# A change to a kernel

A Trainium2 kernel in raw Bass. Each change is traced through the code before it is run; then its result is given, and at the end why.

## The inputs

From the reference program:

~~~python
kernel_name = 'mk_prb_d1_jaxref_r4_58ec1c'
~~~

The reference program's inputs, by name, type and shape:

~~~text
L0_attn_inputs_q: float32 [16, 512, 256]
L0_attn_Wq: float32 [256, 256]
L0_attn_bq: float32 [256]
L0_attn_Wk: float32 [256, 256]
L0_attn_bk: float32 [256]
L0_attn_Wv: float32 [256, 256]
L0_attn_bv: float32 [256]
L0_attn_Wo: float32 [256, 256]
L0_attn_bo: float32 [256]
L0_ffn_w_in: float32 [1024, 256]
L0_ffn_w_out: float32 [256, 512]
L0_ffn_w1: float32 [1024, 256]
L0_ffn_w2: float32 [8, 256, 512]
L0_ffn_wg: float32 [2, 256]
L0_ffn_we: float32 [8, 256]
L0_ffn_gb: float32 [2]
L0_ffn_eb: float32 [8]
~~~

## The kernel

This version passes the check below. Parts that the changes do not touch are left out, as marked.

~~~python
import numpy as np
import concourse.bass as bass
from concourse import mybir
from contextlib import ExitStack
def layer_program(nc, x, w_k, w_v, w_q, w_o, w_in, w_out, w_exp, w_rt, b_q, b_kl, b_vo,
                  c_stay, c_round, out):
    f32, f32r, bf16, i32 = mybir.dt.float32, mybir.dt.float32r, mybir.dt.bfloat16, mybir.dt.int32
    ALU = mybir.AluOpType
    ACT = mybir.ActivationFunctionType
    AX = mybir.AxisListType.X
    P = 128
    B, S, D = 16, 512, 256
    N = B * S
    TB = S // P
    DC = D // P
    HC = 4
    E = 8
# ... lines 18 to 22 left out
    NT = NH * TB
# ... lines 24 to 29 left out
    H1 = 512
    W1 = 2 * 1024
    UNIT = E * HC * D // B
    KS = 7
# ... lines 34 to 39 stand in the diff
            return ctx.enter_context(nc.sbuf_tensor(name, shape, dt))
        def sem(name):
            return ctx.enter_context(nc.semaphore(name))
        def pair(name, shape):
            return sb(name + "_hi", shape, f32r), sb(name + "_lo", shape, f32r)
        KL = D + 10
        wkv_hi, wkv_lo = pair("wkv", [P, DC, KL + D])
        wq_hi, wq_lo = pair("wq", [P, DC, D])
        win_hi, win_lo = pair("win", [P, DC, 1024])
        wout_hi, wout_lo = pair("wout", [P, HC, D])
        wexp_hi, wexp_lo = pair("wexp", [P, W1 + B * UNIT])
        wo = sb("wo", [P, DC, D], f32)
        wstage = sb("wstage", [P, 1024], f32)
        xt = sb("xt", [P, TB, D], f32)
        res = sb("res", [P, TB, D], f32)
        xn = xt
        xnT_hi, xnT_lo = pair("xnT", [P, DC, S])
        kb = sb("kb", [P, TB, D], f32)
        expt = sb("expt", [P, 2, 512], f32)
        relut = sb("relut", [P, 2, 512], f32)
        phik = sb("phik", [P, TB, D], f32)
        v = sb("v", [P, TB, DC, P + 1], f32)
        qn = kb[:, :, :].rearrange("p t n -> p (t n)").rearrange("p (c s) -> p c s", c=DC)
        phiq = sb("phiq", [P, DC, S], f32)
        qn_hi, qn_lo = pair("qn", [P, DC, S])
        gated = sb("gated", [P, 2, S], f32)
        h_hi, h_lo = pair("h", [P, HC, S])
        m_hi, m_lo = pair("m", [P, DC, D])
        NROW = 16 + 4 * NSLOT
        stay = sb("stay", [P, 2 * P + DC * 32 + NROW + 11], f32)
        ident = stay[:, 0:P]
# ... lines 71 to 84 left out
        bvo = sb("bvo", [P, 2 * D], f32)
        bv, bo = bvo[:, 0:D].rearrange("p (c n) -> p c n", c=DC), bvo[:, D:2 * D]
# ... lines 87 to 93 left out
        kvm = relut[:, 0, 0:DC * P].rearrange("p (c n) -> p c n", c=DC)
        kvT = relut[:, 1, 0:DC * P].rearrange("p (c n) -> p c n", c=DC)
# ... lines 96 to 116 left out
        fill = wexp_hi[:, W1 + B * UNIT - 4 * CAP // P:].bitcast(i32).rearrange("p (n w) -> p n w", w=4)
# ... lines 118 to 124 left out
        ends = wstage[0:1, 4 * NT:4 * NT + NSLOT].bitcast(i32)
        zeros = wstage[:, 512:1024]
        tab = wstage[:, 0:4 * NT].bitcast(i32).rearrange("p (n w) -> p n w", w=4)
        cur = sb("cur", [P, 2, TB, 4], i32)
# ... lines 129 to 134 stand in the diff
        rh_hi = [xnT_hi[:, n, :].rearrange("p (j k) -> p j k", j=HC) for n in range(2)] + [h_hi[:, n, :].rearrange("p (j k) -> p j k", j=HC) for n in range(2)]
        rh_lo = [xnT_lo[:, n, :].rearrange("p (j k) -> p j k", j=HC) for n in range(2)] + [h_lo[:, n, :].rearrange("p (j k) -> p j k", j=HC) for n in range(2)]
        ring = [res[:, t, :] for t in range(TB)] + [relut[:, t // 2, (t % 2) * D:(t % 2 + 1) * D] for t in range(TB)]
        pair_mask = crow[:, 0:16]
# ... lines 139 to 148 left out
        bank = [ctx.enter_context(nc.psum_tensor(f"bank{i}", [P, 512], f32)) for i in range(8)]
# ... lines 150 to 169 left out
        t_done = sem("t_done")
# ... lines 171 to 173 left out
        hid_done = sem("hid_done")
        rh_done = sem("rh_done")
        acc_done = sem("acc_done")
        rt_done = sem("rt_done")
        nb_done = sem("nb_done")
        m_done = sem("m_done")
        y_done = sem("y_done")
        info_done = sem("info_done")
        thi = sem("thi")
# ... lines 183 to 187 left out
        sil_rdy = sem("sil_rdy")
        rsil_rdy = sem("rsil_rdy")
        hhi_rdy = sem("hhi_rdy")
        qhi_rdy = sem("qhi_rdy")
# ... lines 192 to 197 stand in the diff
        phiq_rdy = sem("phiq_rdy")
        lg_rdy = sem("lg_rdy")
        oh_rdy = sem("oh_rdy")
        gate_rdy = sem("gate_rdy")
        rg_rdy = sem("rg_rdy")
        kvm_rdy = sem("kvm_rdy")
# ... lines 204 to 207 left out
        qn_rdy = sem("qn_rdy")
        qlo_rdy = sem("qlo_rdy")
        mlo_rdy = sem("mlo_rdy")
        base_rdy = sem("base_rdy")
# ... lines 212 to 220 left out
        res_rdy = sem("res_rdy")
        hlo_rdy = sem("hlo_rdy")
        row_st = sem("row_st")
        hs_st = sem("hs_st")
# ... lines 225 to 236 left out
        def wait(e, s, n):
            if not isinstance(n, int) or n > 0:
                e.wait_ge(s, n)
        def wait_apart(e, s, n):
            wait(e, s, n)
            if not isinstance(n, int):
                e.sem_inc(passed, 1)
# ... lines 244 to 246 left out
        def first_row(b):
            return isinstance(b, int) and b == 0
# ... lines 249 to 257 left out
        stage_kv = [
            (by_chunk(flat(kb)[:, 0:DC * D], D), w_k, wkv_hi[:, :, 0:D], wkv_lo[:, :, 0:D]),
            (wrt_f, w_rt, wkv_hi[:, :, D:KL], wkv_lo[:, :, D:KL]),
            (by_chunk(flat(kb)[:, DC * D:2 * DC * D], D), w_v, wkv_hi[:, :, KL:KL + D], wkv_lo[:, :, KL:KL + D]),
        ]
        stage_q = [(by_chunk(expt[:, 0, :], D), w_q, wq_hi[:, :, :], wq_lo[:, :, :])]
        stage_in = [
            (flat(res), w_in[:, 0, :], win_hi[:, 0, :], win_lo[:, 0, :]),
            (flat(phiq), w_in[:, 1, :], win_hi[:, 1, :], win_lo[:, 1, :]),
# ... lines 267 to 270 left out
        stage_out = [(by_chunk(wstage[:, :], D), w_out, wout_hi[:, :, :], wout_lo[:, :, :])]
        def out_rows(b):
            return out[bass.ds(b * S, S), :].rearrange("(t p) d -> p t d", p=P)
# ... lines 274 to 279 left out
        def pieces(e, at, t, first):
            for i in range(first, first + 2):
                e.dma_start(hb[t][32 * i:32 * i + 32, :].rearrange("p (b f) -> p b f", b=TB),
                            h_d[bass.ds(at, P), i * P:(i + 1) * P].rearrange("(b p) f -> p b f", b=TB)).then_inc(h_ld[t], 16)
        @block.sync
        def _(sp):
            sp.dma_start(xt[:, :, :], x[0, :, :].rearrange("(t p) d -> p t d", p=P)).then_inc(x_ld, 16)
            def loads(done, pairs, stage):
                for to, of in [(buf, of) for buf, of, _, _ in stage] + pairs:
                    sp.dma_start(to, of).then_inc(done, 16)
# ... lines 290 to 293 left out
            loads(out_w_ld, [(bvo[:, :], b_vo), (wo[:, :, :], w_o)], [])
            sp.wait_ge(fill_set, 2)
            for c in range(NCLS):
                sp.dma_start(tab_d[c * CAP:(c + 1) * CAP, :].rearrange("(p n) w -> p n w", p=P), fill[:, :, :]).then_inc(fill_st, 16)
# ... lines 298 to 304 stand in the diff
                else:
                    wait_apart(sp, base_rdy, DC * b)
                    sp.dma_start(out_rows(b - 1), res[:, :, :]).then_inc(base_st, 16)
                    wait_apart(sp, base_st, 16 * b)
                sp.dma_start(res[:, :, :], x_rows(b)).then_inc(r_ld, 16)
                if first_row(b):
                    sp.wait_ge(w1_split, 1)
                    loads(out_w_ld, [], stage_out)
                    sp.wait_ge(ffn_split, 3)
# ... lines 314 to 319 stand in the diff
            for n in range(NCLS + 1):
                if n < NCLS:
                    g, k = divmod(n, NCLS // 2)
                    j, i = PAIRS[k]
                    end = sp.value_load(ends[0:1, 16 * g + 4 * j + i:16 * g + 4 * j + i + 1], min_val=0, max_val=SENT)
# ... lines 325 to 327 left out
                sp.dma_start(h_d[tail, :], zeros).then_inc(zero_st, 16)
            sp.wait_ge(wexp_split, B)
            sp.wait_ge(infoi_rdy, 1)
            sp.wait_ge(zero_st, 16 * (NCLS + 1))
# ... lines 332 to 338 stand in the diff
                for t in range(TB):
                    at = rows_at[t]
                    if first_row(q) and t == 2:
                        sp.wait_ge(qlo_rdy, DC * B)
                    wait_apart(sp, tr_done, TB * q + t - 3)
                    pieces(sp, at, t, 0)
                    sp.dma_start(tab[:, bass.ds(q * TB + t, 1), :].rearrange("p t w -> p (t w)"),
                                 tab_d[bass.ds(at, P), :]).then_inc(tab_ld, 16)
            tiles_in(0)
            sp.wait_ge(base_rdy, DC * B)
            sp.dma_start(out_rows(B - 1), res[:, :, :]).then_inc(base_st, 16)
            with sp.Fori(1, NH) as q:
# ... lines 351 to 361 stand in the diff
            def hidden(j, banks):
                for half in range(2):
                    lo = half * 512 + j * P
                    for c in range(DC):
                        mm = mm3(pe, bank[banks[half]][:, :], win_hi[:, c, lo:lo + P], win_lo[:, c, lo:lo + P],
                                 xnT_hi[:, c, :], xnT_lo[:, c, :], c == 0, c == DC - 1)
                mm.then_inc(hid_done, 1)
            def routed(t, banks):
                for half in range(2):
                    for c in range(DC):
                        mm = mm3(pe, bank[banks[half]][:, :], xnT_hi[:, c, t * P:(t + 1) * P], xnT_lo[:, c, t * P:(t + 1) * P],
                                 w1_hi[:, c, half * H1:(half + 1) * H1], w1_lo[:, c, half * H1:(half + 1) * H1], c == 0, c == DC - 1)
                mm.then_inc(rh_done, 1)
            def batch(b, last):
                for t in range(TB):
                    if t == 0:
                        wait(pe, rg_rdy, TB * b)
                    x_hi, x_lo = xnT_hi[:, :, t * P:(t + 1) * P], xnT_lo[:, :, t * P:(t + 1) * P]
                    for c in range(DC):
                        if t == 0:
                            pe.wait_ge(tlo, DC * b + c + 1)
                        mm = mm3(pe, bank[t][:, 0:KL], x_hi[:, c, :], x_lo[:, c, :],
                                 wkv_hi[:, c, 0:KL], wkv_lo[:, c, 0:KL], c == 0, c == DC - 1)
                    mm.then_inc(k_done, 1)
                    if t == 2:
                        pe.wait_ge(kb_rdy, TB * b + 1)
                    for c in range(DC):
                        mm = mm3(pe, bank[7 if t < 2 else 0][:, (t % 2) * D:(t % 2 + 1) * D], x_hi[:, c, :], x_lo[:, c, :],
                                 wkv_hi[:, c, KL:KL + D], wkv_lo[:, c, KL:KL + D], t % 2 == 0 and c == 0, c == DC - 1, True)
                    if t % 2 == 1:
                        mm.then_inc(v_done, 1)
                if first_row(b):
                    pe.wait_ge(w_split, 2)
                for o in range(DC):
                    if o == 1:
                        wait(pe, base_rdy, DC * b - 1)
                    for c in range(DC):
                        mm = mm3(pe, bank[4 + o][:, :], wq_hi[:, c, o * P:(o + 1) * P], wq_lo[:, c, o * P:(o + 1) * P],
                                 xnT_hi[:, c, :], xnT_lo[:, c, :], c == 0, c == DC - 1)
                    mm.then_inc(q_done, 1)
                if first_row(b):
                    pe.wait_ge(ffn_split, 2)
                    pe.wait_ge(const_set, 1)
                wait(pe, base_rdy, DC * b)
# ... lines 406 to 409 left out
                for c in range(DC):
                    for t in range(TB):
                        mm = pe.matmul(bank[2][:, c * (P + 1):(c + 1) * (P + 1)], phik[:, t, c * P:(c + 1) * P], v[:, t, c, :],
                                       start=(c == 0 and t == 0), stop=(t == TB - 1), skip_group_check=True)
                mm.then_inc(acc_done, 1)
# ... lines 415 to 420 left out
                W = NSLOT
                pe.matmul(bank[5][:, 256:256 + TB * W], triones[:, 0, :], oh[:, :, :].rearrange("p t c -> p (t c)"),
                          start=True, stop=False, skip_group_check=True)
                for n in range(TB, 0, -1):
                    o = 256 + (TB + 1 - n) * W
                    mm = pe.matmul(bank[5][:, o:o + n * W], triones[:, 1, :], oh[:, 0:n, :].rearrange("p t c -> p (t c)"),
                                   start=False, stop=(n == 1), skip_group_check=True)
                mm.then_inc(rt_done, 1)
                pe.wait_ge(phiq_rdy, DC * (b + 1))
                pe.wait_ge(kstep, KS * b + 2)
                pe.wait_ge(gate_rdy, HC * b + 1)
                for c in range(DC):
                    for t in range(TB):
                        mm = pe.matmul(bank[6][32 * t:32 * t + 32, 0:P], khead[:, c, :], phiq[:, c, t * P:(t + 1) * P],
                                       start=(c == 0), stop=(c == DC - 1))
                mm.then_inc(nb_done, 1)
                pe.wait_ge(gate_rdy, HC * b + 2)
# ... lines 438 to 440 left out
                if first_row(b):
                    pe.wait_ge(out_w_ld, 16 * 3)
                pe.wait_ge(kvT_rdy, b + 1)
                for c in range(DC):
                    mm = pe.matmul(bank[4][:, c * D:(c + 1) * D], kvT[:, c, :], wo[:, c, :], start=True, stop=True)
                mm.then_inc(m_done, 1)
# ... lines 447 to 449 left out
                for c in range(DC):
                    mm = pe.matmul(bank[(6, 2)[c]][:, :], spread[:, c, :], qn_hi[:, 1, :], start=True, stop=True)
                    mm.then_inc(nb_done, 1)
                pe.wait_ge(rg_rdy, TB * b + 3)
                hidden(2, (3, 7))
                if last:
                    pe.wait_ge(info_rdy, 1)
                    pe.wait_ge(rank_rd, B)
                    for n in range(3):
                        mm = pe.matmul(bank[5][0:1, n * NT:(n + 1) * NT], info[0:NT, n:n + 1], ident[0:NT, 0:NT],
                                       start=True, stop=True)
# ... lines 461 to 470 stand in the diff
                if first_row(b):
                    pe.wait_ge(ffn_split, 3)
                if last:
                    pe.wait_ge(infoi_rdy, 1)
                for js in ((0, 1), (2,)):
                    pe.wait_ge(hlo_rdy, HC * b + js[-1] + 1)
                    for t in range(TB):
# ... lines 478 to 483 stand in the diff
                    for c in range(DC):
                        mm3(pe, y(t), qn_hi[:, c, t * P:(t + 1) * P], qn_lo[:, c, t * P:(t + 1) * P],
                            m_hi[:, c, :], m_lo[:, c, :], False, False, True)
                    mm = mm3(pe, y(t), h_hi[:, 3, t * P:(t + 1) * P], h_lo[:, 3, t * P:(t + 1) * P],
                             wout_hi[:, 3, :], wout_lo[:, 3, :], False, True, True)
# ... lines 489 to 495 stand in the diff
            pe.wait_ge(infoi_rdy, 1)
            pe.wait_ge(rsil_rdy, TB * B)
            pe.wait_ge(rg_rdy, TB * B)
            expert_regs = [nc.alloc_registers(f"expert{n}", [mybir.EngineType.PE]) for n in range(2 * GT)]
            def experts_in(q, half):
                nc.regs_load(expert_regs[2 * TB * half:2 * TB * (half + 1)],
                             experts_i[:, bass.ds(q * TB, TB), :].rearrange("p t n -> p (t n)"))
            def group(g, last):
                tiles = LAST_TILES if last else GT
                for t in range(tiles):
                    at = [nc.snap(r, [mybir.EngineType.PE], min_val=0, max_val=(E - 1) * HC * D)
                          for r in expert_regs[2 * t:2 * t + 2]]
                    wait(pe, ysum, GT * g + t - 7)
                    if first_row(g) and t in (5, 6):
                        pe.wait_ge(base_rdy, DC * B - 6 + t)
                    pe.wait_ge(tlo2, GT * g + t + 1)
                    for n in range(2):
                        for j in range(HC):
                            off = at[n] + (W1 + j * D)
                            mm = mm3(pe, bank[t][:, n * D:(n + 1) * D], rh_hi[t % TB][:, j, :], rh_lo[t % TB][:, j, :],
                                     wexp_hi[:, bass.ds(off, D)], wexp_lo[:, bass.ds(off, D)],
                                     n == 0 and j == 0, j == HC - 1, True)
                        if n == 0 and t % TB == 0 and not last:
                            experts_in(2 * g + t // TB + 1, 1 - t // TB)
                    mm.then_inc(sw_done, 1)
            experts_in(0, 0)
            rounds(pe, group, NG)
        @block.scalar
        def _(act):
# ... lines 525 to 536 stand in the diff
                act.activation(gated[:, j % 2, :], bank[gate_bank][:, :], ACT.Silu).then_inc(sil_rdy, 1)
            def high(b, j):
                act.wait_ge(gate_rdy, HC * b + j + 1)
                act.copy(h_hi[:, j, :], gated[:, j % 2, :]).then_inc(hhi_rdy, 1)
            def routed_silu(b, t, gate_bank):
                act.wait_ge(rh_done, TB * b + t + 1)
                act.activation(hs[t], bank[gate_bank][:, :], ACT.Silu).then_inc(rsil_rdy, 1)
            def batch(b, last):
                if first_row(b):
                    act.wait_ge(w_split, 2)
                    act.wait_ge(const_set, 1)
                for i in range(2):
                    act.wait_ge(v_done, 2 * b + i + 1)
                    wait(act, acc_done, b)
                    act.copy(v[:, 2 * i:2 * i + 2, :, 0:P],
                             bank[7 if i == 0 else 0][:, :].rearrange("p (t c n) -> p t c n", t=2, c=DC)).then_inc(v_rdy, 1)
                    act.wait_ge(kb_rdy, TB * b + 2 * i + 2)
                    wait(act, hs_st, 16 * TB * b)
# ... lines 555 to 560 left out
                for o in range(DC):
                    act.wait_ge(q_done, DC * b + o + 1)
                    act.wait_ge(phik_rdy, 2 * b + o + 1)
                    act.activation(expt[:, o, :], bank[4 + o][:, :], ACT.Relu, bias=nbq[:, o:o + 1], scale=-1.0).then_inc(neg_rdy, 1)
                    act.activation(relut[:, o, :], bank[4 + o][:, :], ACT.Relu, bias=bq[:, o:o + 1])
                    act.wait_ge(neg_rdy, 4 * b + o + 3)
                    act.activation(expt[:, o, :], expt[:, o, :], ACT.Exp, scale=-1.0).then_inc(eq_rdy, 1)
                wait(act, y_done, DC * b)
                if first_row(b):
# ... lines 570 to 580 left out
                act.copy(m_hi[:, :, :].rearrange("p c n -> p (c n)"), bank[4][:, :]).then_inc(mhi_rdy, 1)
                routed_silu(b, 3, 0)
                for c in range(DC):
                    act.wait_ge(qn_rdy, DC * b + c + 1)
                    act.copy(qn_hi[:, c, :], qn[:, c, :]).then_inc(qhi_rdy, 1)
# ... lines 586 to 588 left out
                high(b, 3)
                if not last:
                    t_high(b + 1)
            act.wait_ge(kv_w_ld, 16 * 4)
# ... lines 593 to 599 stand in the diff
            high_parts(stage_w1[:1])
            rounds(act, batch, B)
            def high_tile(t, g):
                act.wait_ge(tr_done, GT * g + t + 1)
                wait(act, sw_done, GT * g + t - 3)
                act.copy(rh_hi[t % TB], hT[t % 2]).then_inc(thi2, 1)
            def group(g, last):
                tiles = LAST_TILES if last else GT
                if not last:
                    rows_at = rows_of(mybir.EngineType.Activation, g * GT + TB, GT)
                for t in range(tiles):
                    if not first_row(g) or t > 0:
                        if first_row(g) and t == 2:
                            act.wait_ge(y_done, DC * B)
                        high_tile(t, g)
                    if not last:
                        pieces(act, rows_at[t], t % TB, 2)
# ... lines 617 to 623 stand in the diff
            act.wait_ge(hid_done, HC * B)
            act.wait_ge(rh_done, TB * B)
            high_tile(0, 0)
            act.wait_ge(qlo_rdy, DC * B)
# ... lines 628 to 631 left out
        def _(dve):
# ... lines 633 to 641 left out
            def norm(b):
                dve.wait_ge(x_ld, 16 * (b + 1))
                for t in range(TB):
                    ins = dve.bn_stats(stats[:, t, :], xt[:, t, :])
                link(ins)
                if not isinstance(b, int):
                    dve.sem_inc(passed, 1)
                for t in range(TB):
                    ins = dve.bn_aggr(mv[:, t, :], stats[:, t, :])
                link(ins)
                dve.tensor_scalar(var[:, :], mv[:, :, 1], EPS_LN, None, ALU.add).then_inc(var_rdy, 1)
            def normalise(b):
                dve.wait_ge(rstd_rdy, b + 1)
# ... lines 655 to 664 stand in the diff
                link(dve.tensor_reduce(lmax[:, :, 1:3], lg[:, :, 2:10].rearrange("p t (g e) -> p t g e", g=2), AX, ALU.max))
                dve.tensor_tensor(lg[:, :, 0:2], lg[:, :, 0:2], lmax[:, :, 0:1].broadcast_to([P, TB, 2]), ALU.subtract)
                l8 = lg[:, :, 2:10].rearrange("p t (g e) -> p t g e", g=2)
                dve.tensor_tensor(l8, l8, lmax[:, :, 1:3].unsqueeze(3).broadcast_to([P, TB, 2, 4]), ALU.subtract).then_inc(lg_rdy, 1)
            wj = w4[:, :, :].unsqueeze(3).broadcast_to([P, TB, 4, 4])
            wi = w4[:, :, :].unsqueeze(2).broadcast_to([P, TB, 4, 4])
            def probabilities(b):
                dve.wait_ge(ex_rdy, b + 1)
                dve.tensor_tensor(gsum[:, :], ex[:, :, 0], ex[:, :, 1], ALU.add)
                link(dve.tensor_tensor(gg[:, :, 1], ex[:, :, 1], ex[:, :, 0], ALU.is_gt))
                link(dve.tensor_scalar(gg[:, :, 0], gg[:, :, 1], -1.0, 1.0, ALU.mult, ALU.add))
                g4 = gg[:, :, :].unsqueeze(3).broadcast_to([P, TB, 2, 4])
                link(dve.tensor_tensor(exs[:, :, :, :], ex[:, :, 2:10].rearrange("p t (g e) -> p t g e", g=2), g4, ALU.mult))
                link(dve.tensor_tensor(w4[:, :, :], exs[:, :, 0, :], exs[:, :, 1, :], ALU.add))
                link(dve.tensor_reduce(esum[:, :], w4[:, :, :], AX, ALU.add))
# ... lines 680 to 682 left out
            def best_two(b):
# ... lines 684 to 687 left out
                link(dve.tensor_tensor(cmp[:, :, :, :], cmp[:, :, :, :], cmq[:, :, :, :], ALU.add))
                link(dve.tensor_reduce(win[:, :, :], cmp[:, :, :, :], AX, ALU.add))
# ... lines 690 to 697 left out
            rank_bank = bank[5][:, 256:256 + 5 * NSLOT].rearrange("p (t c) -> p t c", c=NSLOT)
            def ranks_in(b):
                dve.wait_ge(rt_done, b + 1)
                dve.tensor_tensor(rank[:, :, :], rank_bank, run[:, :].unsqueeze(1).broadcast_to([P, TB + 1, NSLOT]),
                                  ALU.add).then_inc(rank_rd, 1)
            def table_rows(b):
                wait(dve, row_st, 16 * TB * b)
                wait(dve, hs_st, 16 * TB * b)
# ... lines 706 to 711 left out
                link(dve.tensor_reduce(wts[:, :, 1], q, AX, ALU.add))
                dve.tensor_reduce(pos[:, :], rank[:, 0:TB, :], AX, ALU.add)
# ... lines 714 to 717 left out
                link(dve.tensor_reduce(wts[:, :, 2], q, AX, ALU.add))
                dve.tensor_scalar(tok[:, :], tok[:, :], float(S), None, ALU.add).then_inc(row_rdy, 1)
            def gate(b, j, up_bank):
                dve.wait_ge(sil_rdy, HC * b + j + 1)
                dve.tensor_tensor(gated[:, j % 2, :], gated[:, j % 2, :], bank[up_bank][:, :], ALU.mult).then_inc(gate_rdy, 1)
            def routed_gate(b, t, up_bank):
                dve.wait_ge(rsil_rdy, TB * b + t + 1)
                dve.tensor_tensor(hs[t], hs[t], bank[up_bank][:, :], ALU.mult).then_inc(rg_rdy, 1)
            def batch(b, last):
                start(LN_LINKS + PER * b)
                def k_in(t):
                    dve.wait_ge(k_done, TB * b + t + 1)
                    dve.tensor_tensor(kb[:, t, :], bank[t][:, 0:D], bk, ALU.add)
                    dve.tensor_tensor(lg[:, t, :], bank[t][:, D:KL], brt, ALU.add).then_inc(kb_rdy, 1)
                def phi_k(i):
                    dve.wait_ge(ek_rdy, 2 * b + i + 1)
                    wait(dve, acc_done, b)
                    wait(dve, hs_st, 16 * TB * b)
# ... lines 736 to 743 stand in the diff
                probabilities(b)
                wait(dve, rt_done, b)
                best_two(b)
                if first_row(b):
                    dve.wait_ge(ffn_split, 2)
                for o in range(DC):
                    dve.wait_ge(eq_rdy, DC * b + o + 1)
                    wait(dve, nb_done, 3 * (b - 1) + 1)
                    dve.tensor_tensor(phiq[:, o, :], expt[:, o, :], relut[:, o, :], ALU.add).then_inc(phiq_rdy, 1)
                acc = bank[2][:, 0:DC * (P + 1)].rearrange("p (c n) -> p c n", c=DC)
                if first_row(b):
# ... lines 755 to 762 left out
                for c in range(DC):
                    ins = dve.scalar_tensor_tensor(kvm[:, c, :], bv[:, c, :], ksum[:, c:c + 1], acc[:, c, 0:P],
                                                   ALU.mult, ALU.add)
                ins.then_inc(kstep, 1)
                dve.wait_ge(kstep, KS * b + 3)
# ... lines 768 to 781 stand in the diff
                dve.wait_ge(kstep, KS * b + 4)
                dve.reciprocal(rn, rn).then_inc(kstep, 1)
                dve.wait_ge(kstep, KS * b + 5)
                dve.tensor_copy(rhigh.bitcast(f32r), rn).then_inc(kstep, 1)
                dve.wait_ge(kstep, KS * b + 6)
                dve.scalar_tensor_tensor(rn, rhigh, low_row, rn, ALU.mult, ALU.add).then_inc(kstep, 1)
                dve.wait_ge(kstep, KS * b + 7)
                dve.tensor_tensor(rdiag, rn.unsqueeze(1).broadcast_to([P, TB, P]),
# ... lines 790 to 797 stand in the diff
                dve.tensor_tensor(m_lo[:, :, :].rearrange(mflat), bank[4][:, :], m_hi[:, :, :].rearrange(mflat).bitcast(f32),
                                  ALU.subtract).then_inc(mlo_rdy, 1)
                routed_gate(b, 3, 1)
# ... lines 801 to 808 stand in the diff
                    dve.tensor_tensor(qn_lo[:, c, :], qn[:, c, :], qn_hi[:, c, :].bitcast(f32), ALU.subtract).then_inc(qlo_rdy, 1)
                if last:
# ... lines 811 to 829 stand in the diff
                def step(ins):
                    ins.then_inc(t_link, 1)
                    steps[0] += 1
                    dve.wait_ge(t_link, steps[0])
                step(dve.scalar_tensor_tensor(cnt_i[:, :], run[:, :], float(P - 1), slot_row, ALU.add, ALU.subtract))
# ... lines 835 to 838 left out
                while k < NSLOT:
                    step(dve.tensor_tensor(sums[:, 1 - a, NSLOT:], sums[:, a, NSLOT:],
                                           sums[:, a, NSLOT - k:2 * NSLOT - k], ALU.add))
# ... lines 842 to 847 left out
                step(dve.scalar_tensor_tensor(memt[:, 2, :], first, -float(P), slot_rel, ALU.mult, ALU.add))
                step(dve.scalar_tensor_tensor(memt[:, 2, :], memt[:, 2, :], part128, memb[:, :], ALU.add, ALU.mult))
                step(dve.tensor_reduce(info[:, 0:3], memt, AX, ALU.add))
                dve.tensor_scalar(info[:, 2:3], info[:, 2:3], float(SENT), None, ALU.add).then_inc(info_rdy, 1)
            def low_parts(stage, n):
                for buf, _, hi, lo in stage:
                    n += 1
                    dve.wait_ge(w_round, n)
                    ins = dve.tensor_tensor(lo, buf, hi.bitcast(f32), ALU.subtract)
                ins.then_inc(w_split, 1)
            def transposed(t, g):
                dve.wait_ge(h_ld[t % TB], 64 * (2 * g + t // TB + 1))
                wait(dve, tlo2, GT * g + t - 1)
                dve.transpose(hT[t % 2].rearrange("p j (b k) -> p b j k", b=TB),
                              hb[t % TB].rearrange("p (b j k) -> p b j k", b=TB, j=HC)).then_inc(tr_done, 1)
            def low(t, g):
                dve.wait_ge(thi2, GT * g + t + 1)
                dve.tensor_tensor(rh_lo[t % TB], hT[t % 2], rh_hi[t % TB].bitcast(f32), ALU.subtract).then_inc(tlo2, 1)
            dve.memset(triones[:, 1, :], 1.0)
            dve.memset(v[:, :, :, P:P + 1], 1.0)
            start(0)
# ... lines 869 to 875 stand in the diff
            dve.tensor_scalar(nbq[:, :], bq[:, :], -1.0, None, ALU.mult)
            dve.tensor_copy(triones[:, 0, :], tri_f)
            dve.tensor_copy(spread[:, :, :], spread_f)
# ... lines 879 to 882 left out
            rounds(dve, batch, B)
            def add(t, g, n):
                wts = cur[:, t // TB, t % TB, :].bitcast(f32)
                if n == 0:
                    dve.tensor_scalar(ring[t], bank[t][:, 0:D], wts[:, 1:2], None, ALU.mult).then_inc(ystep, 1)
                else:
                    dve.scalar_tensor_tensor(ring[t], bank[t][:, D:2 * D], wts[:, 2:3], ring[t],
                                             ALU.mult, ALU.add).then_inc(ysum, 1)
            def ahead(step, t, g, last):
                if not last or t < LAST_TILES:
# ... lines 893 to 896 left out
            def group(g, last):
                tiles = LAST_TILES if last else GT
                for t in range(tiles):
                    wait(dve, out_st[t], 16 * g)
                    dve.wait_ge(cur_rdy, 2 * g + t // TB + 1)
                    dve.wait_ge(sw_done, GT * g + t + 1)
                    add(t, g, 0)
                    ahead(low, t + 3, g, last)
                    dve.wait_ge(ystep, GT * g + t + 1)
                    add(t, g, 1)
                    ahead(transposed, t + 4, g, last)
# ... lines 908 to 910 left out
            dve.wait_ge(base_st, 16 * B)
            dve.wait_ge(m_done, B)
            rounds(dve, group, NG)
        @block.gpsimd
        def _(pool):
# ... lines 916 to 920 left out
            def reciprocal_root(b):
                pool.wait_ge(var_rdy, b + 1)
                pool.tensor_tensor(rstd[:, :], var[:, :], mhalf[:, :], ALU.pow).then_inc(rstd_rdy, 1)
            def low(j, n, hhi, hlo):
                pool.wait_ge(hhi, n + 1)
                for half in range(2):
                    cols = slice(half * 256, half * 256 + 256)
                    ins = pool.tensor_tensor(h_lo[:, j, cols], gated[:, j % 2, cols], h_hi[:, j, cols].bitcast(f32), ALU.subtract)
                ins.then_inc(hlo, 1)
            def split(n, to, cols):
                wait_apart(pool, w_ld, 16 * (n + 1))
                half = cols // 2
                for k in range(2):
                    ins = pool.tensor_copy(wexp_hi[:, bass.ds(to + k * half, half)], wstage[:, k * half:(k + 1) * half])
                ins.then_inc(g_link, 1)
                pool.wait_ge(g_link, n + 1)
                for k in range(2):
                    ins = pool.tensor_tensor(wexp_lo[:, bass.ds(to + k * half, half)], wstage[:, k * half:(k + 1) * half],
                                             wexp_hi[:, bass.ds(to + k * half, half)].bitcast(f32), ALU.subtract)
                ins.then_inc(wexp_split, 1)
# ... lines 941 to 946 stand in the diff
                ins.then_inc(res_rdy, 1)
                split(b, b * UNIT + W1, UNIT)
                if last:
                    pool.wait_ge(wexp_split, B)
                    pool.memset(zeros, 0.0).then_inc(zero_set, 1)
                low(0, HC * b, hhi_rdy, hlo_rdy)
                low(1, HC * b + 1, hhi_rdy, hlo_rdy)
                if first_row(b):
                    pool.wait_ge(fill_st, 16 * (NCLS + 1))
# ... lines 956 to 963 stand in the diff
                low(2, HC * b + 2, hhi_rdy, hlo_rdy)
                low(3, HC * b + 3, hhi_rdy, hlo_rdy)
            reciprocal_root(0)
            def cut_in(of, n):
                return [of[:, k * 256:(k + 1) * 256] for k in range(n)]
            def low_part(buf, hi, lo, done):
                for b_, h_, l_ in zip(cut_in(buf, 4), cut_in(hi, 4), cut_in(lo, 4)):
                    ins = pool.tensor_tensor(l_, b_, h_.bitcast(f32), ALU.subtract)
# ... lines 972 to 990 left out
            rounds(pool, batch, B)
            def entries(g, half):
                wait_apart(pool, tab_ld, 16 * TB * (2 * g + half + 1))
                for t in range(TB):
                    wait_apart(pool, out_st[TB * half + t], 16 * g)
                pool.tensor_copy(cur[:, half, :, :], tab[:, bass.ds((2 * g + half) * TB, TB), :]).then_inc(cur_rdy, 1)
                wait_apart(pool, cur_rdy, 2 * g + half + 1)
                pool.tensor_copy(idx_cur[:, half, :], cur[:, half, :, 0]).then_inc(idxc_rdy, 1)
            def scatter(g, t):
# ... lines 1000 to 1002 left out
                pool.indirect_dma_start(out, bass.IndirectOffsetOnAxis(ap=idx_cur[:, t // TB, t % TB:t % TB + 1], axis=0), ring[t], None,
                                        bounds_check=N - 1, oob_is_err=False, compute_op=ALU.add).then_inc(out_st[t], 16)
            def group(g, last):
                for t in range(LAST_TILES if last else GT):
                    scatter(g, t)
                    if not last and t == 1:
                        entries(g, 1)
                    if not last and t == 5:
                        entries(g + 1, 0)
            entries(0, 0)
            pool.wait_ge(base_st, 16 * B)
# ... lines 1014 to 1016 left out
def constants():
    P, D, N = 128, 256, 8192
    p = np.arange(P)
    ident = np.eye(P, dtype=np.float32)
    tri = (p[:, None] < p[None, :]).astype(np.float32)
    head = (p[:, None] // 16 == p[None, :] // 16).astype(np.float32)
    f = (np.arange(2)[None, :, None] * P + p[:, None, None]) // 16
    heads = (f == np.arange(16)[None, None, :]).astype(np.float32)
    heads = np.concatenate([heads, heads], 2)
    spread = np.ascontiguousarray(np.tile(heads.transpose(2, 1, 0), (4, 1, 1)))
    pairs = [(g, j, i) for g in range(2) for j in range(4) for i in range(4) if j < i]
    mask = np.zeros((4, 4), np.float32)
    row, ea, eb = (np.zeros(32, np.float32) for _ in range(3))
    for n, (g, j, i) in enumerate(pairs):
        mask[j, i] = 1
        slot = 16 * g + 4 * j + i
        row[slot], ea[slot], eb[slot] = n * (N + P), (4 * g + j) * 4 * D, (4 * g + i) * 4 * D
    crow = np.concatenate([mask.ravel(), row, ea, eb, row - 12 * (N + P)])
    crow = np.broadcast_to(crow, (P, crow.size))
    part = np.stack([p * P, p] + [t * P + p for t in range(4)] + [-(p // 16 % 2)] + [p // 32 == t for t in range(4)], 1)
    stay = np.concatenate([ident, head, heads.reshape(P, -1), crow, part], 1)
    other = np.concatenate([tri, spread.reshape(P, -1)], 1)
    return {"c_stay": stay.astype(np.float32), "c_round": other.astype(np.float32)}
def kernel(**inputs):
    import concourse.bacc as bacc
    from concourse.bass_utils import run_bass_kernel_spmd
    a = {k: np.asarray(v) for k, v in inputs.items()}
# ... lines 1044 to 1064 stand in the diff
        **constants(),
    }
    arrays = {k: np.ascontiguousarray(v) for k, v in arrays.items()}
    nc = bacc.Bacc("TRN2", target_bir_lowering=False, num_devices=1)
    args = [nc.dram_tensor(k, v.shape, mybir.dt.from_np(v.dtype), kind="ExternalInput").ap() for k, v in arrays.items()]
    args.append(nc.dram_tensor("out", (8192, 256), mybir.dt.float32, kind="ExternalOutput").ap())
    layer_program(nc, *args)
    got = run_bass_kernel_spmd(nc, [arrays], core_ids=[0]).results[0]["out"]
    return got.reshape(16, 512, 256)
~~~

## The check

Each version is built for the chip and then run in the instruction-level simulator with its race detector on. The run must end, and the outputs must be finite and agree with the reference within bounds. A version can fail by a data race, a semaphore race, a deadlock, NaN or inf, wrong values, a read of memory that it has not written, or a refusal by the build. The simulator fills memory that was never written with NaN and refuses most reads of bytes that still belong to an earlier tile. The race detector takes semaphore waits and drains, with what follows from them, as order. Queue order serves between TensorE's matmuls and transposes, except in the row-tile case below; on another engine it does not order a compute instruction's write after an earlier compute instruction's read, whatever the distance. It also counts as data races, when nothing orders them, two engines on one PSUM bank and 32-partition quadrant, reads included; two matmuls from different row tiles of one tiling mode into one bank and quadrant; and two Pool instructions in which different Q7 cores both read or both write the same 16 partitions, the cores being counted from each operand's start partition. A wait on an engine's compute instruction covers its earlier compute instructions. Most reads of SBUF or PSUM bytes last written under another tensor's name are refused, padding included.

## Change 1, to the kernel above

~~~diff
--- before.py
+++ after.py
@@ -34,6 +34,7 @@
     EPS_LN, EPS_N = 1e-5, 1e-6
     h_d = nc.dram_tensor("h_d", (ROWS, H1), f32, kind="Internal").ap()
     tab_d = nc.dram_tensor("tab_d", (ROWS, 4), i32, kind="Internal").ap()
+    xn_d = nc.dram_tensor("xn_d", (S, D), f32, kind="Internal").ap()
     ctx = ExitStack()
     with ctx:
         def sb(name, shape, dt):
@@ -129,6 +130,8 @@
         idx_cur = sb("idx_cur", [P, 2, TB], i32)
         hs = [phik[:, 0:2, :].rearrange("p t d -> p (t d)"), phik[:, 2:4, :].rearrange("p t d -> p (t d)"),
               expt[:, 0, :], expt[:, 1, :]]
+        xn_blocks = xt[:, :, :].rearrange("p t d -> p (t d)").rearrange("p (b c k) -> p b c k", c=DC, k=32)
+        xT = phik[:, :, :].rearrange("p t d -> p (t d)").rearrange("p (c s) -> p c s", c=DC)
         hb = [xt[:, 0:2, :].rearrange("p t d -> p (t d)"), xt[:, 2:4, :].rearrange("p t d -> p (t d)"),
               kb[:, 0:2, :].rearrange("p t d -> p (t d)"), kb[:, 2:4, :].rearrange("p t d -> p (t d)")]
         hT = [phiq[:, n, :].rearrange("p (j k) -> p j k", j=HC) for n in range(2)]
@@ -192,6 +195,9 @@
         mhi_rdy = sem("mhi_rdy")
         kvT_rdy = sem("kvT_rdy")
         xn_rdy = sem("xn_rdy")
+        xn_st = sem("xn_st")
+        xn_ld = sem("xn_ld")
+        xT_rdy = sem("xT_rdy")
         tlo = sem("tlo")
         kb_rdy = sem("kb_rdy")
         phik_rdy = sem("phik_rdy")
@@ -298,7 +304,10 @@
             sp.dma_start(tab_d[SENT:ROWS, :], fill[:, 0, :]).then_inc(fill_st, 16)
             def load(b, last):
                 if not last:
-                    sp.wait_ge(t_done, DC * (b + 1))
+                    if first_row(b):
+                        sp.wait_ge(t_done, DC)
+                    else:
+                        wait_apart(sp, xT_rdy, 2 * b)
                     sp.dma_start(xt[:, :, :], x_rows(b + 1)).then_inc(x_ld, 16)
                 if first_row(b):
                     sp.wait_ge(ffn_split, 1)
@@ -314,6 +323,13 @@
                 else:
                     sp.wait_ge(wexp_split, b)
                 sp.dma_start(wstage[:, 0:UNIT], w_exp[:, bass.ds(b * UNIT + W1, UNIT)]).then_inc(w_ld, 16)
+                if not last:
+                    wait_apart(sp, xn_rdy, b + 2)
+                    sp.dma_start(xn_d.rearrange("(t p) d -> p t d", p=P), xn[:, :, :]).then_inc(xn_st, 16)
+                    wait_apart(sp, xn_st, 16 * (b + 1))
+                    for i in range(4):
+                        sp.dma_start(xt[32 * i:32 * i + 32, :, :].rearrange("p t d -> p (t d)").rearrange("p (b f) -> p b f", f=D // 4),
+                                     xn_d[:, i * (D // 4):(i + 1) * (D // 4)].rearrange("(b p) f -> p b f", p=32)).then_inc(xn_ld, 16)
             rounds(sp, load, B)
             sp.wait_ge(zero_set, 1)
             sp.wait_ge(ends_rdy, 1)
@@ -332,7 +348,7 @@
             sp.wait_ge(fill_st, 16 * (NCLS + 1))
             sp.wait_ge(row_st, 16 * TB * B)
             sp.wait_ge(hs_st, 16 * TB * B)
-            sp.wait_ge(t_done, DC * B)
+            sp.wait_ge(xT_rdy, 2 * (B - 1))
             def tiles_in(q):
                 wait_apart(sp, tab_ld, 16 * TB * q)
                 rows_at = rows_of(mybir.EngineType.SP, q * TB, TB)
@@ -351,11 +367,13 @@
                 tiles_in(q)
         @block.tensor
         def _(pe):
-            def transposes(b):
-                pe.wait_ge(xn_rdy, b + 1)
+            def first_transposes():
+                pe.wait_ge(xn_rdy, 1)
                 for c in range(DC):
                     for t in range(TB):
-                        mm = pe.transpose(bank[2 + 2 * c][:, t * P:(t + 1) * P], xn[:, t, c * P:(c + 1) * P], ident)
+                        for i in range(4):
+                            at = i * (D // 4) + c * 32
+                            mm = pe.matmul(bank[2 + 2 * c][32 * i:32 * i + 32, t * P:(t + 1) * P], xn[:, t, at:at + 32], ident, start=True, stop=True)
                     mm.then_inc(t_done, 1)
             w1_hi = wexp_hi[:, 0:W1].rearrange("p (c n) -> p c n", c=DC)
             w1_lo = wexp_lo[:, 0:W1].rearrange("p (c n) -> p c n", c=DC)
@@ -461,10 +479,6 @@
                     mm.then_inc(info_done, 1)
                 pe.wait_ge(rg_rdy, TB * (b + 1))
                 hidden(3, (0, 1))
-                pe.wait_ge(mlo_rdy, b + 1)
-                pe.wait_ge(qn_rdy, DC * (b + 1))
-                if not last:
-                    transposes(b + 1)
                 def y(t):
                     return bank[5 + t // 2][:, (t % 2) * D:(t % 2 + 1) * D]
                 pe.wait_ge(rank_rd, b + 1)
@@ -478,6 +492,7 @@
                         for j in js:
                             mm3(pe, y(t), h_hi[:, j, t * P:(t + 1) * P], h_lo[:, j, t * P:(t + 1) * P],
                                 wout_hi[:, j, :], wout_lo[:, j, :], t % 2 == 0 and j == 0, False, True)
+                pe.wait_ge(mlo_rdy, b + 1)
                 pe.wait_ge(qlo_rdy, DC * (b + 1))
                 pe.wait_ge(hlo_rdy, HC * (b + 1))
                 for t in range(TB):
@@ -489,7 +504,7 @@
                     if t % 2 == 1:
                         mm.then_inc(y_done, 1)
             pe.wait_ge(kv_w_ld, 16 * 4)
-            transposes(0)
+            first_transposes()
             pe.wait_ge(w_split, 1)
             rounds(pe, batch, B)
             pe.wait_ge(wexp_split, B)
@@ -525,12 +540,16 @@
             def high_parts(stage):
                 for buf, _, hi, _ in stage:
                     act.copy(hi, buf).then_inc(w_round, 1)
+            def first_high():
+                for c in range(DC):
+                    act.wait_ge(t_done, c + 1)
+                    act.copy(xnT_hi[:, c, :], bank[2 + 2 * c][:, :]).then_inc(thi, 1)
             def t_high(b):
-                for c in range(DC):
-                    act.wait_ge(t_done, DC * b + c + 1)
-                    wait(act, hid_done, HC * b)
-                    wait(act, rh_done, TB * b)
-                    act.copy(xnT_hi[:, c, :], bank[2 + 2 * c][:, :]).then_inc(thi, 1)
+                act.wait_ge(xT_rdy, 2 * b)
+                act.wait_ge(hid_done, HC * b)
+                act.wait_ge(rh_done, TB * b)
+                for c in range(DC):
+                    act.copy(xnT_hi[:, c, :], xT[:, c, :]).then_inc(thi, 1)
             def silu(b, j, gate_bank):
                 act.wait_ge(hid_done, HC * b + j + 1)
                 wait(act, hlo_rdy, HC * b + j - 1)
@@ -593,7 +612,7 @@
             high_parts(stage_kv)
             act.wait_ge(q_w_ld, 16 * 4)
             high_parts(stage_q)
-            t_high(0)
+            first_high()
             act.wait_ge(in_w_ld, 16 * 2)
             high_parts(stage_in)
             act.wait_ge(w1_ld, 16 * 2)
@@ -617,7 +636,7 @@
             act.wait_ge(infoi_rdy, 1)
             act.wait_ge(zero_st, 16 * (NCLS + 1))
             act.wait_ge(hs_st, 16 * TB * B)
-            act.wait_ge(t_done, DC * B)
+            act.wait_ge(xT_rdy, 2 * (B - 1))
             rows_at = rows_of(mybir.EngineType.Activation, 0, TB)
             for t in range(2):
                 pieces(act, rows_at[t], t, 2)
@@ -655,10 +674,26 @@
                 for t in range(TB):
                     ins = dve.tensor_scalar(xn[:, t, :], xt[:, t, :], mv[:, t, 0:1], rstd[:, t:t + 1], ALU.subtract, ALU.mult)
                 ins.then_inc(xn_rdy, 1)
+            def first_low():
+                for c in range(DC):
+                    dve.wait_ge(thi, c + 1)
+                    dve.tensor_tensor(xnT_lo[:, c, :], bank[2 + 2 * c][:, :], xnT_hi[:, c, :].bitcast(f32), ALU.subtract).then_inc(tlo, 1)
+            def x_transposed(b, half):
+                if half == 0:
+                    dve.wait_ge(xn_ld, 64 * b)
+                    dve.wait_ge(hs_st, 16 * TB * b)
+                dve.transpose(xT[:, :, half * 256:half * 256 + 256].rearrange("p c (b k) -> p b c k", k=32),
+                              xn_blocks[:, 8 * half:8 * half + 8, :, :]).then_inc(xT_rdy, 1)
             def t_low(b):
                 for c in range(DC):
                     dve.wait_ge(thi, DC * b + c + 1)
-                    dve.tensor_tensor(xnT_lo[:, c, :], bank[2 + 2 * c][:, :], xnT_hi[:, c, :].bitcast(f32), ALU.subtract).then_inc(tlo, 1)
+                    dve.tensor_tensor(xnT_lo[:, c, :], xT[:, c, :], xnT_hi[:, c, :].bitcast(f32), ALU.subtract).then_inc(tlo, 1)
+            def base(b):
+                dve.wait_ge(res_rdy, b + 1)
+                for n in range(2):
+                    dve.wait_ge(y_done, DC * b + n + 1)
+                    two = res[:, 2 * n:2 * n + 2, :].rearrange("p t d -> p (t d)")
+                    dve.tensor_tensor(two, two, bank[5 + n][:, :], ALU.add).then_inc(base_rdy, 1)
             def logits_in(b):
                 dve.wait_ge(kb_rdy, TB * (b + 1))
                 link(dve.tensor_tensor(lmax[:, :, 0], lg[:, :, 0], lg[:, :, 1], ALU.max))
@@ -736,8 +771,14 @@
                     dve.scalar_tensor_tensor(phik[:, 2 * i:2 * i + 2, :].rearrange("p t n -> p (t n)"),
                                              kb[:, 2 * i:2 * i + 2, :].rearrange("p t n -> p (t n)"), 0.0,
                                              expt[:, i, :], ALU.max, ALU.add).then_inc(phik_rdy, 1)
+                if not first_row(b):
+                    if not last:
+                        norm(b + 1)
+                    base(b - 1)
                 for t in range(TB):
                     k_in(t)
+                    if t == 1 and not first_row(b) and not last:
+                        normalise(b + 1)
                 phi_k(0)
                 logits_in(b)
                 phi_k(1)
@@ -768,14 +809,16 @@
                 dve.tensor_tensor(kvm[:, :, :], kvm[:, :, :], head.unsqueeze(1).broadcast_to([P, DC, P]),
                                   ALU.mult).then_inc(kvm_rdy, 1)
                 gate(b, 1, 1)
-                dve.wait_ge(kvm_rdy, b + 1)
-                dve.transpose(kvT.rearrange("p c n -> p (c n)"), kvm.rearrange("p c n -> p (c n)")).then_inc(kvT_rdy, 1)
                 ranks_in(b)
                 if last:
                     dve.wait_ge(wexp_split, B)
                     dve.wait_ge(rank_rd, B)
                     dve.tensor_copy(ends, rank[0:1, TB, :]).then_inc(ends_rdy, 1)
                 table_rows(b)
+                dve.wait_ge(kvm_rdy, b + 1)
+                dve.transpose(kvT.rearrange("p c n -> p (c n)"), kvm.rearrange("p c n -> p (c n)")).then_inc(kvT_rdy, 1)
+                if first_row(b):
+                    norm(1)
                 routed_gate(b, 1, 1)
                 dve.wait_ge(nb_done, 3 * b + 1)
                 dve.tensor_scalar(rn, bank[6][:, 0:P], EPS_N, None, ALU.max).then_inc(kstep, 1)
@@ -790,8 +833,8 @@
                                   own_block.unsqueeze(2).broadcast_to([P, TB, P]), ALU.mult).then_inc(rn_rdy, 1)
                 if last:
                     tile_list()
-                else:
-                    norm(b + 1)
+                if first_row(b):
+                    normalise(1)
                 routed_gate(b, 2, 7)
                 dve.wait_ge(mhi_rdy, b + 1)
                 mflat = "p c n -> p (c n)"
@@ -801,8 +844,6 @@
                 for c in range(DC):
                     dve.wait_ge(nb_done, 3 * b + 2 + c)
                     dve.tensor_tensor(qn[:, c, :], phiq[:, c, :], bank[(6, 2)[c]][:, :], ALU.mult).then_inc(qn_rdy, 1)
-                if not last:
-                    normalise(b + 1)
                 gate(b, 2, 7)
                 for c in range(DC):
                     dve.wait_ge(qhi_rdy, DC * b + c + 1)
@@ -811,19 +852,18 @@
                     dve.wait_ge(info_done, 1)
                     dve.tensor_copy(experts_i.rearrange("p t n -> p n t"), bank[5][0:1, 0:2 * NT].rearrange("p (n t) -> p n t", n=2))
                     dve.tensor_copy(at_i, bank[5][0:1, 2 * NT:3 * NT]).then_inc(infoi_rdy, 1)
+                if not last:
+                    x_transposed(b + 1, 0)
                 gate(b, 3, 1)
                 if not last:
+                    x_transposed(b + 1, 1)
                     t_low(b + 1)
                 if last:
                     for t in range(2):
                         transposed(t, 0)
                     for t in range(2):
                         low(t, 0)
-                dve.wait_ge(res_rdy, b + 1)
-                for n in range(2):
-                    dve.wait_ge(y_done, DC * b + n + 1)
-                    two = res[:, 2 * n:2 * n + 2, :].rearrange("p t d -> p (t d)")
-                    dve.tensor_tensor(two, two, bank[5 + n][:, :], ALU.add).then_inc(base_rdy, 1)
+                    base(b)
             def tile_list():
                 dve.wait_ge(v_link, LN_LINKS + PER * (B - 1) + RT_LINKS)
                 steps = [0]
@@ -869,7 +909,7 @@
             norm(0)
             normalise(0)
             low_parts(stage_kv, 0)
-            t_low(0)
+            first_low()
             low_parts(stage_q, len(stage_kv))
             dve.wait_ge(q_w_ld, 16 * 4)
             dve.wait_ge(kv_w_ld, 16 * 4)
@@ -941,6 +981,8 @@
             def batch(b, last):
                 def scatter(d, src, t, done):
                     pool.indirect_dma_start(d, bass.IndirectOffsetOnAxis(ap=pos_i[:, t:t + 1], axis=0), src, None).then_inc(done, 16)
+                if not first_row(b) and not last:
+                    reciprocal_root(b + 1)
                 pool.wait_ge(r_ld, 16 * (b + 1))
                 for t in range(TB):
                     ins = pool.tensor_tensor(res[:, t, :], res[:, t, :], bo, ALU.add)
@@ -956,8 +998,8 @@
                 wait_apart(pool, row_rdy, b + 1)
                 for t in range(TB):
                     scatter(tab_d, rows[:, t, :], t, row_st)
-                if not last:
-                    reciprocal_root(b + 1)
+                if first_row(b):
+                    reciprocal_root(1)
                 for t in range(TB):
                     wait_apart(pool, rg_rdy, TB * b + t + 1)
                     scatter(h_d, hs[t], t, hs_st)
@@ -1044,21 +1086,23 @@
     def chunks(w):
         k, n = w.shape
         return np.ascontiguousarray(w.reshape(k // 128, 128, n).transpose(1, 0, 2))
+    def blocks(w):
+        return np.ascontiguousarray(w.reshape(4, 2, 32, -1).transpose(0, 2, 1, 3).reshape(128, 2, -1))
     def every(b):
         return np.ascontiguousarray(np.broadcast_to(b, (128, b.size)))
     w1 = a["L0_ffn_w1"].reshape(2, 4, 4, 32, 256).transpose(0, 2, 1, 3, 4).reshape(1024, 256)
-    w1 = chunks(w1.T).reshape(128, -1)
+    w1 = blocks(w1.T).reshape(128, -1)
     w2 = np.ascontiguousarray(a["L0_ffn_w2"].transpose(0, 2, 1).reshape(8, 4, 128, 256).transpose(2, 0, 1, 3)).reshape(128, -1)
     arrays = {
         "x": a["L0_attn_inputs_q"],
-        "w_k": chunks(a["L0_attn_Wk"]),
-        "w_v": chunks(a["L0_attn_Wv"]),
-        "w_q": chunks(a["L0_attn_Wq"]),
+        "w_k": blocks(a["L0_attn_Wk"]),
+        "w_v": blocks(a["L0_attn_Wv"]),
+        "w_q": blocks(a["L0_attn_Wq"]),
         "w_o": chunks(a["L0_attn_Wo"]),
-        "w_in": chunks(a["L0_ffn_w_in"].T),
+        "w_in": blocks(a["L0_ffn_w_in"].T),
         "w_out": chunks(a["L0_ffn_w_out"].T),
         "w_exp": np.concatenate([w1, w2], 1),
-        "w_rt": chunks(np.concatenate([a["L0_ffn_wg"], a["L0_ffn_we"]], 0).T),
+        "w_rt": blocks(np.concatenate([a["L0_ffn_wg"], a["L0_ffn_we"]], 0).T),
         "b_q": np.ascontiguousarray(a["L0_attn_bq"].reshape(2, 128).T),
         "b_kl": every(np.concatenate([a["L0_attn_bk"], a["L0_ffn_gb"], a["L0_ffn_eb"]])),
         "b_vo": every(np.concatenate([a["L0_attn_bv"], a["L0_attn_bo"]])),
~~~

### Trace

1. Hunks in order.
 - DRAM `xn_d` (512x256 f32) is added.
 - Views: `xn_blocks` over `xt`, and `xT` over `phik`, whose bytes `hs[0]` and `hs[1]` also use.
 - Semaphores `xn_st`, `xn_ld`, `xT_rdy` are added.
 - SP: the x load waits `xT_rdy 2b` for b>0. A store `xn` -> `xn_d` and four reloads into `xt` are added. The tail waits change from `t_done` to `xT_rdy`.
 - PE: `first_transposes` becomes matmuls that each write 32 partitions, for batch 0 only. The waits `mlo_rdy b+1` and `qn_rdy DC*(b+1)` before `y` go with the transposes, and `mlo_rdy` comes back later.
 - ACT: `first_high` is added; `t_high` reads `xT`.
 - DVE: `first_low`, `x_transposed` and `base` are added. `norm`, `normalise`, the kvT transpose and the base addition move.
 - Pool: `reciprocal_root` moves.
 - Host: `blocks` orders the rows of five weights.

2. Layout. The reload puts `xn[32b+p, 64i+f]` at partition 32i+p, column 64b+f. `xn_blocks` splits f into c and k, and the 32x32 block transpose gives `xT[32i+k, c, 32b+p] = xn[32b+p, 64i+32c+k]`. `blocks` reshapes rows to (4,2,32) and moves them to partition (i,k), chunk c, so row 64i+32c+k lands at (32i+k, c). These match. In `first_transposes`, `at = 64i+32c` with 32 columns writes partitions 32i..32i+31 of bank 2 or 4, the same order. Each start clears bits only in its own quadrant and bank, and nothing accumulates there. `w_o` and `w_out` are not contracted over x features and keep `chunks`. Values agree.

3. Are `xt` and `xn_d` ordered in load(0)? `t_done 2`, x[1] into `xt`, `norm(1)` waits `x_ld 32`, `normalise(1)` brings `xn_rdy` to 2, the store, `xn_st 16`, then four reloads bring `xn_ld` to 64. `x_transposed(1,0)` waits `64 * 1`. Load(1) waits `xT_rdy 2`, which covers both halves' reads. The next store to `xn_d` follows `xn_rdy 3`, hence `x_ld 48`, hence `xT_rdy 2`, hence `xn_ld 64`. Full counts are used throughout, so this chain closes, for b=14 too (`x_transposed(15)` waits 960, the fifteenth group of 64).

4. Is `xT` over `phik` safe? The wait `hs_st, 16 * TB * b` in `x_transposed(b, 0)` covers all four scatters of the previous batch, so `hs[0]` and `hs[1]` have been read. ACT's copies are seen through `thi`. DVE's own reads in `t_low` come before `phi_k` writes `phik`; DVE queue order does not order that pair, but `tlo` -> PE -> `k_done` -> DVE in `k_in` does for the middle batches.

5. Does anything deadlock? Batch 0: DVE gives `row_rdy 1` and `var_rdy 2` before waiting `rstd_rdy 2`; Pool passes `low(0)`, `low(1)` and the row scatters, then runs `reciprocal_root(1)`. SP waits on `xn_rdy 2` only after it has issued the `w_ld` load. Batch b>0: Pool starts with `reciprocal_root(b+1)`, DVE's `norm(b+1)` needs `x_ld 16(b+2)`, which SP issues after `xT_rdy 2b`, and only then SP waits `base_rdy DC*b`, which `base(b-1)` supplies right after `norm(b+1)`. PE's `base_rdy DC*b - 1` before bank 5 needs only that. `x_transposed(b+1,0)` waits for scatters whose `rg_rdy` is already given. No cycle appears.

6. The moved links: a middle batch still has one `norm` between its `start` calls, so the per-batch count is unchanged. The last batch has none, as before. The bodies of `start` and `link` are left out.

7. What did the removed PE waits protect? Bank 6 is written by `pe.matmul(bank[(6, 2)[c]][:, :], spread[:, c, :], ...)` with c=0, and DVE reads it in `dve.tensor_tensor(qn[:, c, :], phiq[:, c, :], bank[(6, 2)[c]][:, :], ALU.mult).then_inc(qn_rdy, 1)`. Next, `y(t)` is `bank[5 + t // 2]`, so `y(2)` and `y(3)` write bank 6 with start set at t=2, j=0, in the pass `js = (0, 1)`. Before the change `qn_rdy, DC * (b + 1)` stood ahead of it, even in a batch without transposes. Is another wait now enough?

8. PE waits after the spread matmuls, batch 0:
 - `rg_rdy 3`, then hidden(2); `rg_rdy 4`, then hidden(3). `rg_rdy 4` comes from `routed_gate(b, 3, 1)`, which stands on DVE directly before the qn loop. A wait covers earlier instructions, not the later qn reads.
 - `rank_rd 1` comes from `ranks_in`, well before.
 - `ffn_split 3`: SP waits for it in load(0) before the `w_ld` load, which Pool's `split(0)` needs, and that comes before `low(0)`.
 - `hlo_rdy 2` comes from Pool's `low(1)`. That precedes `reciprocal_root(1)` in Pool's program. DVE's `normalise(1)` waits for `rstd_rdy 2` and stands before the qn loop. `hlo_rdy 2` can therefore be reached with no qn read done, whatever ACT's omitted lines hold.

9. The later waits do not help. `hlo_rdy 3` leads back through `gate(b, 2, 7)`, after qn, but it stands before the `js = (2,)` pass, when bank 6 has already been overwritten. `qlo_rdy` is later still. In the last batch `infoi_rdy 1` does cover qn. Batches 0 to 14 have no such line.

10. Could the PE instructions in between order it? hidden(3) and `y(0)`, `y(1)` take time, but time is not a wait. The PSUM rule in the Trainium skill is that TensorE writing and VectorE reading one bank and quadrant must be kept apart by a semaphore. Here all four quadrants of bank 6 are shared and no semaphore edge runs from the qn read to the y write.

11. Bank 2 (c=1) is next written by the next batch's accumulations at t=2, after `qlo_rdy`, so it is covered. Bank 4's readers are covered by `mlo_rdy`, back before the `m_hi` products. Those products wait `qlo_rdy 2`, so `qn_lo` is safe as well.

12. Weighing: values, DMA chains and progress hold on the printed lines. The unordered pair in bank 6 is already there in batch 0 on every schedule, since no chain of waits links the two. The forecast is that the race detector reports DVE's read of bank 6 in the qn product against PE's first `y(2)` matmul.

Verdict before the run: it fails with a data race (chance of passing: 6 in 100).

### Result

The version failed with a data race.

~~~text
PsumBankConflict: PSUM bank conflict (core 0): PE WRITE(bank6) and the earlier DVE READ(bank6) both use PSUM bank 6, partitions 0-31, and nothing orders them: the earlier instruction is DVE instruction #105 and engine PE is only synchronized with DVE instructions through #104.
Prior Instruction I-4126 : DVE TensorTensor wait:S[nb_done]>=2 out=[dt.float32@kb_set:[[1024, 128], [1, 512]]] in=[dt.float32@phiq_set:[[1024, 128], [1, 512]], dt.float32@bank6_set:[[512, 128], [1, 512]]] op=AluOpType.mult  update:S[qn_rdy]++1
Current Instruction I-799 :  PE Matmult out=[dt.float32@bank6_set:[[512, 128], [1, 256]]] in=[dt.float32r@wout_hi_set:[[1024, 128], [1, 256]], dt.float32r@h_hi_set+256:[[2048, 128], [1, 128]]] start_tensor_calc=True stop_tensor_calc=False tile_size=(128, 128) tile_position=(0, 0) 
~~~

## Trying a fix

Steps 7 to 9 found this fault: DVE #105 is the c=0 qn product reading bank 6, and PE I-799 is the first `y(2)` matmul, synchronized only through #104. A repair can put `qn_rdy` before the `y` passes; `mlo_rdy` can stay late.

~~~diff
--- before.py
+++ after.py
@@ -480,4 +480,5 @@
                 pe.wait_ge(rg_rdy, TB * (b + 1))
                 hidden(3, (0, 1))
+                pe.wait_ge(qn_rdy, DC * (b + 1))
                 def y(t):
                     return bank[5 + t // 2][:, (t % 2) * D:(t % 2 + 1) * D]
~~~

The wait covers both qn products before any `y` write, in every batch. Those products need `nb_done` and `mhi_rdy`, whose PE work is issued earlier, and `rg_rdy 4` already leads up to them, so no cycle appears. The batchwise count is the one the kernel used before. The remaining risk is a second fault hidden by this one in the moved norm, base or transpose lines, since several link and reload details are left out. Chance of passing: 83 in 100.

The patched version passed the check.

The pass confirms in the simulator that the restored `qn_rdy` wait orders the bank 6 pair and that no second fault was hidden; the patched version was not run on a chip. It cures the fault and keeps the change. It gives up a possible overlap of `y(0)` and `y(1)`, which write bank 5, with the qn products. A wait before `y(2)` for `DC * b + 1` would order the pair too, but was not run.

## Why change 1 failed

The rule that decides the case is on the Trainium skill's page on PSUM: a TensorE write and a VectorE read of one bank and quadrant need a semaphore between them. Before the change, the `qn_rdy` wait in front of the transposes gave that order. On a chip an overlap raises `PSUM_COLLISION`, and an early write would give qn wrong data. Whether the timing brings that about is not run.

The trace in hindsight. The forecast was right. Step 7 found what the removed wait guarded, and steps 8 and 9 decided the case by going through the PE waits that remained. Step 12 named the pair that the message reports.

One count in step 1 is false: `blocks` orders the rows of six weights, not five (`w_k`, `w_v`, `w_q`, `w_in`, `w_rt` and the `w1` part of `w_exp`). The verdict does not rest on it. Step 6 rests partly on the left-out bodies of `start` and `link`.

The pass of the patched version supports the conclusions of steps 2 to 6 and 11 in the simulator: values, the `xn_d` chain, `xT` over `phik`, progress, and banks 2 and 4. It tests those parts together, not each alone. The trace named no second fault, and none showed.

To carry over. When work is moved off an engine and its waits are deleted with it, check each deleted wait against the later instructions of that engine, above all those that reuse a PSUM bank which another engine reads. A wait on an instruction just before that read does not cover the read.
